# A change to a kernel

A Trainium2 kernel in raw Bass. Each change is traced through the code before it is run; then its result is given, and at the end why.

## The inputs

From the reference program:

~~~python
kernel_name = 'mk_seq_preln_d1_jaxref_r4_13ca23'
~~~

The reference program's inputs, by name, type and shape:

~~~text
L0_attn_x: float32 [8, 512, 256]
L0_attn_wq: float32 [256, 256]
L0_attn_wk: float32 [256, 256]
L0_attn_wv: float32 [256, 256]
L0_attn_wo: float32 [256, 256]
L0_attn_wg1: float32 [256, 128]
L0_attn_wg2: float32 [128, 256]
L0_attn_norm_w: float32 [256]
L0_ffn_centroids: float32 [8, 256]
L0_ffn_ln_g: float32 [8, 256]
L0_ffn_ln_b: float32 [8, 256]
L0_ffn_w1: float32 [8, 1024, 256]
L0_ffn_b1: float32 [8, 1024]
L0_ffn_w2: float32 [8, 256, 1024]
L0_ffn_b2: float32 [8, 256]
~~~

## The kernel

This version passes the check below. Parts that the changes do not touch are left out, as marked.

~~~python
from contextlib import ExitStack
from collections import namedtuple
import numpy as np
import concourse.bass as bass
from concourse import mybir
ALU = mybir.AluOpType
ACT = mybir.ActivationFunctionType
F32 = mybir.dt.float32
BF16 = mybir.dt.bfloat16
F32R = mybir.dt.float32r
I32 = mybir.dt.int32
U8 = mybir.dt.uint8
AX_X = mybir.AxisListType.X
P = 128
EPS = 1e-5
Step = namedtuple("Step", "half par of")
def before(s, n):
    v = s.par - n
    return Step(s.half + v // s.of, v % s.of, s.of)
def number(s):
    return s.half * s.of + s.par
def need(eng, sem, per, s, k):
    base = per * s.par + k + 1
    if not isinstance(s.half, int):
        eng.wait_ge(sem, s.half * (s.of * per) + base)
    elif s.of * per * s.half + base > 1:
        eng.wait_ge(sem, s.of * per * s.half + base)
def start_at_one(eng, sems):
    for s in sems:
        eng.sem_inc(s, 1)
def build_program(nc, x, wq, wk, wv, wo, wg1, wg2, norm_w, centroids_t, ln_g, ln_b, w1_t, b1, w2_t, b2, out):
    NSEQ, T, D = x.shape
    G1 = wg1.shape[1]
    E = b2.shape[0]
    F = w1_t.shape[1] // (E * (D // P))
    TJ = T // P
    DC = D // P
# ... lines 38 to 40 left out
    N = NSEQ * T
    NT = N // P
    TILES = NT + E - 1
    TS = TILES + 1
    LEVELS = 7
# ... lines 46 to 57 stand in the diff
            return ctx.enter_context(nc.sbuf_tensor(name, shape, dt))
        def sem(name):
            return ctx.enter_context(nc.semaphore(name))
        w2_sb = sb("w2_sb", [P, E * FC * D], F32)
        PHASE1_AB = 24576
        ARENA = 33808
        arena_at = nc.sbuf_base
        arena = sb("arena", [P, ARENA], F32)
        class Layout:
            def __init__(self, at, end):
                self.at, self.end = at, end
            def take(self, n):
                self.at += n
                assert self.at <= self.end, (self.at, self.end)
                return arena[:, self.at - n:self.at]
            def take_rounded(self, name, n):
                self.take(n)
                return nc.alloc_sbuf_tensor_at(name, [P, n], F32R, offset=arena_at + 4 * (self.at - n))[:, :]
        lay = Layout(0, PHASE1_AB)
# ... lines 77 to 94 left out
        lay = Layout(PHASE1_AB, ARENA)
        o_sb = lay.take(TJ * D)
        o_t = lay.take(DC * T)
        x_res = lay.take(TJ * D)
# ... lines 99 to 104 stand in the diff
        w1_now = [lay3.take(DC * F) for _ in range(SLOTS)]
        lay3 = Layout(PHASE1_AB, ARENA)
# ... lines 107 to 137 stand in the diff
        ones = sb("ones", [P, P], F32)
        masks = sb("masks", [P, LEVELS * NCH * HALF], U8)
        y_out = [k_mix[i // 2][:, i % 2 * D:(i % 2 + 1) * D] for i in range(SLOTS)]
# ... lines 141 to 162 stand in the diff
        var_eps = {n: sb(f"{n}_vareps", [P, (2 if n == "u" else 1) * TJ], F32) for n in "xou"}
        rstd = {n: sb(f"{n}_rstd", [P, (2 if n == "u" else 1) * TJ], F32) for n in "xou"}
        shift = {n: sb(f"{n}_shift", [P, (2 if n == "u" else 1) * TJ], F32) for n in "xou"}
        neg_mean = {n: sb(f"{n}_neg_mean", [P, TJ], F32) for n in "xou"}
        base_scale = sb("base_scale", [P, TJ], F32)
        bank_a = [ctx.enter_context(nc.psum_tensor(f"bank_a{i}", [P, 512], F32)) for i in range(2)]
        bank_l = [ctx.enter_context(nc.psum_tensor(f"bank_l{i}", [P, 512], F32)) for i in range(2)]
        bank_b = [ctx.enter_context(nc.psum_tensor(f"bank_b{i}", [P, 512], F32)) for i in range(2)]
        bank_c = [ctx.enter_context(nc.psum_tensor(f"bank_c{i}", [P, 512], F32)) for i in range(2)]
# ... lines 172 to 181 left out
        s_const = sem("constants_ready")
# ... lines 183 to 187 left out
        s_ve = {n: sem(f"{n}_var_eps") for n in "xou"}
        s_rstd = {n: sem(f"{n}_rstd_ready") for n in "xou"}
        s_shift = {n: sem(f"{n}_shift_ready") for n in "xou"}
        s_neg = {n: sem(f"{n}_neg_mean_ready") for n in "xou"}
        s_bscale = sem("base_scale_ready")
# ... lines 193 to 195 left out
        s_tp = sem("xn_transposed")
        s_xnt = sem("xnt_ready")
        s_kz = sem("kz_done")
# ... lines 199 to 201 left out
        s_qz = sem("qz_done")
        s_qs = sem("q_sigmoid_ready")
        s_q = sem("q_ready")
        s_g1z = sem("g1z_done")
        s_g1 = sem("g1_ready")
        s_vz = sem("vz_done")
        s_v = sem("v_ready")
        s_gz = sem("gatez_done")
        s_gate = sem("gate_ready")
        s_qk = sem("qk_ready")
        s_tree = sem("decay_tree")
        s_q0 = sem("q0_ready")
        s_dz = sem("diag_summed")
        s_at0 = sem("attn_diag_set")
        s_lev = sem("level_scores")
# ... lines 217 to 219 left out
        s_k7 = sem("k_transposed")
        s_kt = sem("k_tok_ready")
        s_kv = sem("kv_done")
        s_state = sem("state_ready")
        s_o = sem("o_done")
        s_og = sem("o_gated")
        s_on = sem("on_ready")
        s_ot = sem("on_transposed")
        s_ont = sem("ont_ready")
        s_y = sem("proj_done")
        s_x1 = sem("x1_ready")
        s_t2 = sem("x1_transposed")
        s_x1t = sem("x1t_ready")
        s_affz = sem("aff_done")
        s_best = sem("best_ready")
        s_aff = sem("aff_ready")
# ... lines 236 to 248 stand in the diff
        s_h = sem("h_done")
        s_hb = sem("h_biased")
        s_hr = sem("h_ready")
# ... lines 252 to 258 stand in the diff
            return buf.rearrange("p (j d) -> p j d", d=w)
        def tree(buf, l):
            n = H * T
            at = 0 if l == 0 else 2 * n - (2 * n >> l)
# ... lines 263 to 269 left out
        PAIR = 4 * P
# ... lines 271 to 275 left out
        def chunk(buf, h, c, which):
            at = (h * TJ // 2 + c // 2) * PAIR + which[c % 2]
# ... lines 278 to 302 left out
        def need_apart(eng, sem, per, s, k):
            need(eng, sem, per, s, k)
            eng.sem_inc(s_held, 1)
        def column(buf, t):
# ... lines 307 to 322 stand in the diff
                a = Step(i // 2, i % 2, 2)
                step(a if i < NSEQ else None, before(a, 1) if 0 < i <= NSEQ else None, before(a, 2) if i > 1 else None,
                     before(a, -1) if i + 1 < NSEQ else None)
            for i in range(NSEQ + 2):
                at(i)
        def rounds(eng, turn):
            for i in range(SLOTS):
                turn(Step(0, i, SLOTS))
            with eng.Fori(1, LAST - 1) as r:
                for i in range(SLOTS):
                    turn(Step(r, i, SLOTS))
            for i in range((LAST - 1) * SLOTS, TILES):
                turn(Step(i // SLOTS, i % SLOTS, SLOTS))
        def exists(t):
            return not isinstance(t.half, int) or number(t) < TILES
        @block.sync
        def _(sp):
# ... lines 340 to 353 left out
            def step(a, b, c, nxt):
                if nxt is not None and b is not None:
                    need_apart(sp, s_xn, TJ, b, TJ)
                    sp.dma_start(tiles(x_sb[nxt.par]), seq_rows(x_t, nxt)).then_inc(s_x[nxt.par], 16)
                if b is not None:
                    need_apart(sp, s_x1, 2, b, 0)
                    sp.dma_start(tiles(x_res), seq_rows(x_t, b)).then_inc(s_xres, 16)
                if c is not None:
# ... lines 362 to 364 left out
                    sp.dma_start(seq_rows(rows_t, c), tiles(row_sb, RW)).then_inc(s_row_out, 16)
            pipeline(sp, step)
            need(sp, s_y, 2, Step(NSEQ // 2 - 1, 1, 2), 2)
            sp.wait_ge(s_row_out, 16 * NSEQ + 16)
            sp.dma_start(b2_sb, b2.rearrange("e f -> (e f)").partition_broadcast(P)).then_inc(s_b2, 16)
            def turn(t):
                p = t.par
# ... lines 372 to 382 stand in the diff
                made += 1
                ins.then_inc(s_setup, 1)
                pool.wait_ge(s_setup, made)
            own(pool.memset(ident[:, :], 0.0))
            own(pool.affine_select(out=ident[:, :], in_=ident[:, :], compare_op=ALU.not_equal, fill=1.0, base=0,
                                   pattern=[[-1, P]], channel_multiplier=1))
            pool.memset(minus_half[:, :], -0.5)
            own(pool.memset(ones[:, :], 1.0))
# ... lines 391 to 396 stand in the diff
                for side in range(2):
                    pool.wait_ge(s_setup, made + 1 + side * 2 * LEVELS)
                    for l in range(LEVELS):
                        h = 2 ** l
                        for odd in range(2):
                            at = (2 * l + odd) * HALF
                            view = mask_f[:, at:at + HALF].rearrange("p (n h) -> p n h", h=h)
                            sign = -1 if side else 1
                            pool.affine_select(out=view, in_=view, compare_op=ALU.is_ge, fill=0.0,
                                               base=(1 + odd) * h - 1 if side else -odd * h,
                                               pattern=[[-sign * 2 * h, HALF // h], [0, h]],
                                               channel_multiplier=sign).then_inc(s_setup, 1)
                pool.wait_ge(s_setup, made + 1 + 4 * LEVELS)
                pool.sem_inc(s_mask, 1)
            def norm(n, s):
# ... lines 412 to 415 left out
                pool.tensor_tensor(rstd[n][:, :], var_eps[n][:, :], minus_half[:, 0:TJ], ALU.pow).then_inc(s_rstd[n], 1)
                need(pool, s_rstd[n], 1, s, 1)
                need(pool, s_neg[n], 1, s, 1)
                pool.tensor_tensor(shift[n][:, :], neg_mean[n][:, :], rstd[n][:, :], ALU.mult).then_inc(s_shift[n], 1)
            def double_norm(s):
                need_apart(pool, s_mom["u"], TJ, s, TJ)
                pool.tensor_scalar(neg_mean["u"][:, :], mom["u"][:, :, 0], -1.0, None, ALU.mult).then_inc(s_neg["u"], 1)
                pool.tensor_scalar(var_eps["u"][:, 0:TJ], mom["u"][:, :, 1], EPS, None, ALU.add).then_inc(s_ve["u"], 1)
                pool.tensor_scalar(var_eps["u"][:, TJ:2 * TJ], mom["u"][:, :, 1], 1.0 + EPS, EPS * EPS, ALU.mult,
                                   ALU.add).then_inc(s_ve["u"], 1)
                need(pool, s_ve["u"], 2, s, 2)
                pool.tensor_tensor(rstd["u"][:, :], var_eps["u"][:, :], minus_half[:, :], ALU.pow).then_inc(s_rstd["u"], 1)
                need(pool, s_rstd["u"], 1, s, 1)
                need(pool, s_neg["u"], 1, s, 1)
                pool.tensor_tensor(shift["u"][:, :].rearrange("p (two j) -> p two j", two=2),
# ... lines 431 to 440 stand in the diff
                if a is not None:
                    dec = decay[a.par]
                    need(pool, s_f0, H, a, H)
                    need(pool, s_state, 5, before(a, 2), 5)
                    for l in range(1, LEVELS + 1):
# ... lines 446 to 448 left out
                        pool.tensor_tensor(tree(dec, l), two[:, :, 0], two[:, :, 1], ALU.mult).then_inc(s_tree, 1)
# ... lines 450 to 452 left out
                    pool.tensor_tensor(split_chunks(qk), split_chunks(q_raw), keys(kq[a.par]), ALU.mult).then_inc(s_qk, 1)
# ... lines 454 to 461 left out
                if a is not None:
                    need(pool, s_o, 2, before(a, 2), 2)
                    pool.tensor_tensor(queries(kq[a.par]), q_raw.rearrange("p (m s) -> p m s", s=2 * P),
                                       tree(dec, 0).rearrange("p (m s) -> p m s", s=2 * P), ALU.mult).then_inc(s_q0, 1)
# ... lines 466 to 506 stand in the diff
        def _(act):
            start_at_one(act, [s_mix, s_xn, s_f, s_on, s_xnt, s_k, s_qs, s_g1, s_v, s_gate, s_kt, s_ont, s_x1t, s_alpha, s_zn, s_base, s_xl, s_hr])
            act.dma_start(wg1_sb.rearrange("p (c n) -> p c n", c=DC), wg1.rearrange("(c p) n -> p c n", p=P)).then_inc(s_wvg, 16)
# ... lines 510 to 513 left out
            def mix(b, l, h):
# ... lines 515 to 517 left out
                for odd in range(2):
                    if l > 0:
                        need(act, s_up, 2 * H * LEVELS, b, 2 * (H * (l - 1) + h) + odd + 1)
                    copy(mixed_to(k_mix[l % 2], h, l, odd), mixed_from(kq[b.par], h, l, odd)).then_inc(s_mix, 1)
# ... lines 522 to 596 left out
                def of(s, f, *args):
                    if s is not None:
                        f(s, *args)
# ... lines 600 to 638 left out
                        o_norm(b, j)
                of(c, rows_of)
                of(c, alphas)
# ... lines 642 to 648 stand in the diff
                need(act, s_h, 2, before(t, 2), 2)
                for i in range(DC):
                    act.activation(xl_t[t.par % 2][:, i * P:(i + 1) * P], bank_b[0][:, i * P:(i + 1) * P], ACT.Identity,
                                   bias=b_col[:, bass.ds(e * DC + i, 1)], scale=g_col[:, bass.ds(e * DC + i, 1)]).then_inc(s_xl, 1)
# ... lines 653 to 658 left out
            def turn(t):
                relu(t)
                if exists(before(t, -2)):
                    gains(before(t, -2))
            act.wait_ge(s_row_out, 16 * NSEQ + 16)
            gains(Step(0, 0, SLOTS))
            gains(Step(0, 1, SLOTS))
# ... lines 666 to 672 stand in the diff
                    need(pe, s_q0, 1, b, 1)
                need(pe, s_mix, 2 * H * LEVELS, b, 2 * (H * l + h + 1))
                need(pe, s_pick, 2 * LEVELS, b, 2 * max(l - 1, 0))
# ... lines 676 to 678 left out
                ins.then_inc(s_lev, 1)
            def transposes(a, i):
# ... lines 681 to 684 left out
                m.then_inc(s_tp, 1)
# ... lines 686 to 746 left out
            def outputs(b, half, between=None):
                need(pe, s_pick, 2 * LEVELS, b, 2 * LEVELS)
                need(pe, s_state, 5, b, 5)
                for c in (2 * half, 2 * half + 1):
                    for h in range(H):
# ... lines 752 to 758 left out
                        if (c % 2, h) == (1, H - 1):
                            m.then_inc(s_o, 1)
                        if between is not None:
                            between(2 * (c * H + h))
                            between(2 * (c * H + h) + 1)
            def o_transposes(c, i):
                if i == 0:
# ... lines 766 to 771 stand in the diff
                m.then_inc(s_ot, 1)
            def out_proj(c, half, j):
                need(pe, s_ont, DC, c, DC)
# ... lines 775 to 778 left out
                if j == 1:
                    m.then_inc(s_y, 1)
            def x1_transposes(c):
                need(pe, s_x1, 2, c, 2)
                for i in range(DC):
                    for j in range(TJ):
                        m = pe.transpose(bank_c[i][:, j * P:(j + 1) * P], tiles(x1)[:, j, i * P:(i + 1) * P], ident[:, :])
                    m.then_inc(s_t2, 1)
            def affinity(c, n):
                j, i = n // DC, n % DC
                if n == 0:
                    need(pe, s_x1t, DC, c, DC)
                m = pe.matmul(bank_c[0][:, j * E:(j + 1) * E], x1_t[:, i * T + j * P:i * T + (j + 1) * P],
# ... lines 792 to 797 stand in the diff
                        f(s, *args)
                if b is not None and isinstance(b.half, int) and number(b) == 0:
                    pe.wait_ge(s_wo, DC)
# ... lines 801 to 845 left out
                if a is None:
                    of(b, outputs, 0)
                    of(b, outputs, 1)
# ... lines 849 to 854 stand in the diff
                of(a, diagonal, 0)
                if b is not None:
# ... lines 857 to 876 stand in the diff
                need(pe, s_xl, DC, t, 0)
                for i in range(DC):
                    m = pe.transpose(bank_b[0][:, i * P:(i + 1) * P], gathered[p][:, i * P:(i + 1) * P], ident[:, :])
                m.then_inc(s_zt, 1)
            def up(t):
                need(pe, s_xl, DC, t, DC)
                pe.wait_ge(s_w1[t.par], t.half * 16 + 16)
                for k in range(FC):
# ... lines 885 to 889 left out
                    if k % 4 == 3:
                        m.then_inc(s_h, 1)
            def down(t):
# ... lines 893 to 895 left out
                for k in range(FC):
                    if k % 4 == 0:
                        need(pe, s_hr, 2, t, k // 4 + 1)
# ... lines 899 to 905 stand in the diff
            pe.wait_ge(s_w2, 16 * E)
            def turn(t):
                if exists(before(t, -1)):
                    up(before(t, -1))
                if exists(before(t, -2)):
                    z_transposes(before(t, -2))
                down(t)
            rounds(pe, turn)
# ... lines 914 to 920 stand in the diff
            def moments(n, s):
                need(dve, s_shift[n], 1, s, 0)
                for j in range(TJ):
# ... lines 924 to 928 left out
            def x_stats(a):
                dve.wait_ge(s_x[a.par], a.half * 16 + 16)
# ... lines 931 to 940 left out
            def pick(b, l):
# ... lines 942 to 945 left out
                for odd in range(2):
# ... lines 947 to 949 left out
                    dve.copy_predicated(picked(attn_t[b.par], l, odd), mask, scores.rearrange("p m (n h) -> p m n h", h=2 ** l)).then_inc(s_pick, 1)
            def attn_diagonal(a, h):
                need(dve, s_o, 2, before(a, 2), 2)
                need(dve, s_dz, H, a, h + 1)
                dve.tensor_tensor(attn_t[a.par][:, h * T:(h + 1) * T].rearrange("p (n t) -> p n t", t=P),
                                  bank_a[1 - h][:, :].rearrange("p (n t) -> p n t", t=P),
                                  ident[:, :].unsqueeze(1).broadcast_to([P, TJ, P]), ALU.mult).then_inc(s_at0, 1)
# ... lines 957 to 969 stand in the diff
                dve.scalar_tensor_tensor(out=cent, in0=bank_c[0][:, 0:E].unsqueeze(1).broadcast_to([P, DC, E]), scalar=-1.0 / D,
                                         in1=cent, op0=ALU.mult, op1=ALU.add).then_inc(s_cent, 1)
            def decays(a, h):
                need(dve, s_f, H, a, h + 1)
                f = tree(decay[a.par], 0)[:, h * T:(h + 1) * T]
                dve.scalar_tensor_tensor(out=f, in0=f, scalar=0.5, in1=f, op0=ALU.is_equal,
                                         op1=ALU.subtract).then_inc(s_f0, 1)
            def q_mult(a, h):
                need(dve, s_qs, H, a, h + 1)
                dve.tensor_tensor(q_raw[:, h * T:(h + 1) * T], bank_a[h][:, :], q_raw[:, h * T:(h + 1) * T],
                                  ALU.mult).then_inc(s_q, 1)
            def residual(c, half):
                need(dve, s_y, 2, c, half + 1)
                if half == 0:
                    dve.wait_ge(s_xres, number(c) * 16 + 16)
# ... lines 985 to 1012 left out
            def step(a, b, c, nxt):
                def of(s, f, *args):
                    if s is not None:
                        f(s, *args)
# ... lines 1017 to 1024 left out
                    of(b, gating, 1)
                def level(l):
                    of(b, update, l, 0)
                    if l > 0:
# ... lines 1029 to 1034 stand in the diff
                    moments("o", c)
                level(1)
                level(2)
                of(nxt, x_stats)
# ... lines 1039 to 1058 left out
                if a is None:
                    of(b, states)
                    of(b, output)
                    if b is not None:
                        need(dve, s_og, 2, b, 2)
# ... lines 1064 to 1074 stand in the diff
                                    mask_f.rearrange("p (l s) -> p l s", s=HALF).unsqueeze(2).broadcast_to([P, 2 * LEVELS, PAIRS, HALF])).then_inc(s_mask, 1)
                    dve.wait_ge(s_mask, 2)
            x_stats(Step(0, 0, 2))
            dve.wait_ge(s_wo_in, 32)
            for i in range(DC):
                dve.tensor_scalar(wo_sb[:, i * D:(i + 1) * D], wo_sb[:, i * D:(i + 1) * D], norm_col[:, i:i + 1], None,
                                  ALU.mult).then_inc(s_wo, 1)
            pipeline(dve, step)
            done = 0
            def own(ins):
                nonlocal done
# ... lines 1086 to 1157 stand in the diff
                need(dve, s_hr, 2, t, 0)
                need(dve, s_h, 2, t, n + 1)
                b = b1_col[:, bass.ds(e * FC + n * FC // 2, FC // 2)]
                dve.tensor_tensor(h_sb[:, n * 512:(n + 1) * 512].rearrange("p (k t) -> p k t", t=P),
                                  bank_a[n][:, :].rearrange("p (k t) -> p k t", t=P),
                                  b.unsqueeze(2).broadcast_to([P, FC // 2, P]), ALU.add).then_inc(s_hb, 1)
            def finish(t):
# ... lines 1165 to 1168 left out
                dve.tensor_tensor(y_sb, bank_c[p % 2][:, 0:D], b2_sb[:, bass.ds(e * D, D)], ALU.add).then_inc(s_yb, 1)
                need(dve, s_yb, 1, t, 1)
                if not isinstance(t.half, int) or t.half > 0:
                    dve.wait_ge(s_out[p], t.half * 16)
                dve.scalar_tensor_tensor(out=y_out[p], in0=y_sb, scalar=gathered[p][:, 2 * D:2 * D + 1],
                                         in1=gathered[p][:, D:2 * D], op0=ALU.mult, op1=ALU.add).then_inc(s_yo, 1)
            def turn(t):
                one = before(t, -1) if exists(before(t, -1)) else None
                if one is not None:
                    bias_h(one, 0)
                if not isinstance(t.half, int) or number(t) > 0:
                    finish(before(t, 1))
                if one is not None:
                    bias_h(one, 1)
# ... lines 1183 to 1186 left out
def kernel(**inputs):
# ... lines 1188 to 1196 left out
    E, F, D = g["ffn_w1"].shape
# ... lines 1198 to 1215 left out
~~~

## The check

Each version is built for the chip and then run in the instruction-level simulator with its race detector on. The run must end, and the outputs must be finite and agree with the reference within bounds. A version can fail by a data race, a semaphore race, a deadlock, NaN or inf, wrong values, a read of memory that it has not written, or a refusal by the build. The simulator fills memory that was never written with NaN and refuses most reads of bytes that still belong to an earlier tile. The race detector takes semaphore waits and drains, with what follows from them, as order. Queue order serves between TensorE's matmuls and transposes, except in the row-tile case below; on another engine it does not order a compute instruction's write after an earlier compute instruction's read, whatever the distance. It also counts as data races, when nothing orders them, two engines on one PSUM bank and 32-partition quadrant, reads included; two matmuls from different row tiles of one tiling mode into one bank and quadrant; and two Pool instructions in which different Q7 cores both read or both write the same 16 partitions, the cores being counted from each operand's start partition. A wait on an engine's compute instruction covers its earlier compute instructions. Most reads of SBUF or PSUM bytes last written under another tensor's name are refused, padding included.

## Change 1, to the kernel above

~~~diff
--- before.py
+++ after.py
@@ -46,12 +46,13 @@
     HALF = P // 2
     QSCALE = (2.0 * P) ** -0.5
     RW = 2 * D + 1
-    SKIP = 2 * N
+    REGION = N
     SLOTS = 4
     PAIRS = NCH // 2
     LAST = (TILES - 1) // SLOTS
     assert D == 2 * P and T == 4 * P and G1 == P and NSEQ % 2 == 0 and E == 8
     rows = nc.dram_tensor("routed_rows", (N, RW), F32, kind="Internal").ap()
+    listed = nc.dram_tensor("rows_by_expert", (E * REGION, 1), I32, kind="Internal").ap()
     ctx = ExitStack()
     with ctx:
         def sb(name, shape, dt):
@@ -99,6 +100,7 @@
         x1 = lay.take(TJ * D)
         x1_t = lay.take(DC * T)
         wo_sb = lay.take(DC * D)
+        lay2 = Layout(lay.at, ARENA - (TJ * RW + 4))
         row_sb = Layout(ARENA - (TJ * RW + 4), ARENA).take(TJ * RW + 4)[:, 0:TJ * RW]
         mask_f = x1[:, 0:LEVELS * 2 * HALF]
         lay3 = Layout(0, PHASE1_AB)
@@ -107,31 +109,22 @@
         gathered = [lay3.take(RW + 3)[:, 0:RW] for _ in range(SLOTS)]
         h_sb = lay3.take(F)
         h_act = lay3.take(F)
-        lay2 = Layout(PHASE1_AB, ARENA)
-        WIDE = NT * E
-        aff_max = lay2.take(NT)
-        is_max = lay2.take(WIDE)
-        first = lay2.take(NT)
-        onehot = lay2.take(WIDE)
-        count_e = lay2.take(WIDE)
-        cum_e = lay2.take(WIDE)
-        place = is_max
-        slot = lay2.take(NT)
+        earlier = lay2.take(P)
+        is_max = lay2.take(TJ * E)
+        first = lay2.take(TJ)
+        hot = lay2.take(E * (TJ + 1))
+        upto = lay2.take(E * (TJ + 1))
+        carry = lay2.take(E * (TJ + 1))
+        place = lay2.take(TJ * E)
+        slot_f = lay2.take(NT)
         slot_i = lay2.take(NT).bitcast(I32)
-        hi_i = lay2.take(NT).bitcast(I32)
-        lo_i = lay2.take(NT).bitcast(I32)
-        hi_f = lay2.take(NT)
-        lo_f = lay2.take(NT)
-        small = lay2.take(12 * E)
+        ids = lay2.take(NT).bitcast(I32)
+        region_e = lay2.take(E)
+        small = lay2.take(10 * E)
         ntile_i = lay2.take(2 * E).bitcast(I32)
         ge_f = lay2.take(TS * E)
-        texp_f = lay2.take(TS)
-        slot_f = lay2.take(4 * TS)
-        lo_hot = lay2.take(NT * P // 2).bitcast(BF16)
-        hi_hot = lay2.take(NT * 3 * TS // 2).bitcast(BF16)
-        hot = hi_hot.rearrange("p (t k s) -> p t k s", k=3, s=TS)
-        wide = [P, NT, TS]
-        iota_r = lay2.take(P)
+        by_ge = lay2.take(TS * E)
+        per_tile = lay2.take(7 * TS)
         k_mix = [sb(f"k_mix{i}", [P, PAIRS * P], F32)[:, :] for i in range(2)]
         b2_sb = Layout(max(lay2.at, lay3.at), ARENA).take(E * D)
         ident = sb("ident", [P, P], F32)
@@ -141,22 +134,19 @@
         over_masks = masks[:, :].bitcast(F32)
         xl_t = [over_masks[:, i * DC * P:(i + 1) * DC * P] for i in range(2)]
         y_sb = over_masks[:, 2 * DC * P:2 * DC * P + D]
-        not_below = over_masks[:, 2 * DC * P + D:2 * DC * P + D + P]
         norm_col = sb("norm_col", [P, DC], F32)
         cent_sb = sb("cent_sb", [P, DC * E], F32)
         g_col = sb("g_col", [P, E * DC], F32)
         b_col = sb("b_col", [P, E * DC], F32)
         b1_col = sb("b1_col", [P, E * FC], F32)
-        aff = sb("aff", [P, NT * E], F32)
+        aff = sb("aff", [P, TJ * E], F32)
         iota_e = sb("iota_e", [P, E], F32)
         iota_t = sb("iota_t", [P, TS], F32)
         iota_p = sb("iota_p", [P, 1], F32)
         minus_half = sb("minus_half", [P, 2 * TJ], F32)
         tile_expert = sb("tile_expert", [P, TS], I32)
         take_idx = sb("take_idx", [P, TS], I32)
-        put_idx = sb("put_idx", [P, TS], I32)
-        take_now = sb("take_now", [P, SLOTS], I32)
-        put_now = sb("put_now", [P, SLOTS], I32)
+        id_of = sb("id_of", [P, TS], I32)
         aff_best = sb("aff_best", [P, TJ], F32)
         stat = {n: sb(f"{n}_stat", [P, TJ, 6], F32) for n in "xou"}
         mom = {n: sb(f"{n}_mom", [P, TJ, 2], F32) for n in "xou"}
@@ -236,13 +226,15 @@
         s_alpha = sem("alpha_ready")
         s_base = sem("base_ready")
         s_zn = sem("zn_ready")
-        s_r = sem("route_step")
-        s_rank = sem("ranks_done")
-        s_hot = sem("onehots_ready")
-        s_hot_t = sem("onehots_times_tile_ready")
-        s_inv = sem("inverse_done")
+        s_route = sem("row_slots_step")
+        s_rank = sem("rows_ranked")
+        s_slot = sem("row_slots_ready")
+        s_sloti = sem("row_slots_integer")
+        s_total = sem("rows_counted")
+        s_r = sem("tile_table_step")
         s_idx = sem("indices_ready")
-        s_take = sem("take_idx_ready")
+        s_listed = sem("rows_listed")
+        s_ids = [sem(f"ids_gathered{i}") for i in range(SLOTS)]
         s_rows = [sem(f"rows_gathered{i}") for i in range(SLOTS)]
         s_zt = sem("z_transposed")
         s_xl = sem("xl_ready")
@@ -252,7 +244,6 @@
         s_ye = sem("y_done")
         s_yb = sem("y_biased")
         s_yo = sem("y_ready")
-        s_put = sem("put_idx_ready")
         s_out = [sem(f"rows_out{i}") for i in range(SLOTS)]
         s_mask = sem("mask_made")
         def tiles(buf, w=D):
@@ -307,16 +298,14 @@
             if isinstance(t.half, int):
                 return buf[:, number(t):number(t) + 1]
             return buf[:, bass.ds(number(t), 1)]
-        def aff_of(c):
-            if isinstance(c.half, int):
-                return aff[:, number(c) * TJ * E:(number(c) + 1) * TJ * E]
-            return aff[:, bass.ds(number(c) * (TJ * E), TJ * E)]
+        def by_e(ap, n=TJ):
+            return ap.rearrange("p (j e) -> p j e", e=E)
+        hot5 = hot.rearrange("p (e j) -> p e j", e=E)
+        upto5 = upto.rearrange("p (e j) -> p e j", e=E)
         def expert_of(t):
             if isinstance(t.half, int):
                 return tile_expert[0:1, number(t):number(t) + 1]
             return tile_expert[0:1, bass.ds(number(t), 1)]
-        def ones_wide():
-            return ones[:, 0:1].broadcast_to([P, WIDE])
         block = ctx.enter_context(nc.Block())
         def pipeline(eng, step):
             def at(i):
@@ -372,11 +361,11 @@
                 e = sp.value_load(expert_of(t), min_val=0, max_val=E - 1)
                 need(sp, s_h, 2, before(t, SLOTS), 2)
                 sp.dma_start(w1_now[p], w1_t[:, bass.ds(e * (DC * F), DC * F)]).then_inc(s_w1[p], 16)
-            sp.wait_ge(s_idx, 3)
+            sp.wait_ge(s_idx, 2)
             rounds(sp, turn)
         @block.gpsimd
         def _(pool):
-            start_at_one(pool, [*s_ve.values(), *s_neg.values(), *s_rstd.values(), *s_shift.values(), s_tree, s_qk, s_q0, s_bscale, s_take, s_put])
+            start_at_one(pool, [*s_ve.values(), *s_neg.values(), *s_rstd.values(), *s_shift.values(), s_sloti, s_tree, s_qk, s_q0, s_bscale])
             made = 0
             def own(ins):
                 nonlocal made
@@ -391,6 +380,15 @@
             pool.iota(iota_e[:, :], pattern=[[1, E]], base=0, channel_multiplier=0, allow_small_or_imprecise_dtypes=True)
             pool.iota(iota_t[:, :], pattern=[[1, TS]], base=0, channel_multiplier=0, allow_small_or_imprecise_dtypes=True)
             own(pool.iota(iota_p[:, :], pattern=[[0, 1]], base=0, channel_multiplier=1, allow_small_or_imprecise_dtypes=True))
+            pool.iota(ids, pattern=[[P, NT]], base=0, channel_multiplier=1)
+            pool.iota(region_e, pattern=[[REGION, E]], base=0, channel_multiplier=0, allow_small_or_imprecise_dtypes=True)
+            pool.memset(earlier, 1.0)
+            pool.memset(carry, 1.0)
+            own(pool.memset(upto, 0.0))
+            own(pool.affine_select(out=earlier, in_=earlier, compare_op=ALU.is_gt, fill=0.0, base=0,
+                                   pattern=[[1, P]], channel_multiplier=-1))
+            own(pool.memset(carry.rearrange("p (e j) -> p e j", e=E)[:, :, 0], 0.0))
+            own(pool.tensor_copy(upto5[0:1, :, TJ], region_e[0:1, :]))
             pool.sem_inc(s_const, 1)
             def make_masks():
                 pool.memset(mask_f, 1.0).then_inc(s_setup, 1)
@@ -431,10 +429,21 @@
                                    neg_mean["u"][:, :].unsqueeze(1).broadcast_to([P, 2, TJ]),
                                    rstd["u"][:, :].rearrange("p (two j) -> p two j", two=2), ALU.mult).then_inc(s_shift["u"], 1)
                 pool.tensor_scalar(base_scale[:, :], rstd["u"][:, 0:TJ], 1.0, None, ALU.add).then_inc(s_bscale, 1)
+            def list_rows(c):
+                n = number(c)
+                need(pool, s_slot, 2, c, 2)
+                pool.tensor_copy(slot_i[:, n * TJ:(n + 1) * TJ], slot_f[:, n * TJ:(n + 1) * TJ]).then_inc(s_sloti, 1)
+                need_apart(pool, s_sloti, 1, c, 1)
+                for j in range(TJ):
+                    t = n * TJ + j
+                    pool.indirect_dma_start(out=listed, out_offset=bass.IndirectOffsetOnAxis(ap=slot_i[:, t:t + 1], axis=0),
+                                            in_=ids[:, t:t + 1], in_offset=None).then_inc(s_listed, 16)
             def step(a, b, c, nxt):
                 if c is not None and b is not None:
                     need(pool, s_on, TJ, c, 0)
                     norm("o", c)
+                if c is not None and number(c) > 0:
+                    list_rows(before(c, 1))
                 if nxt is not None:
                     need(pool, s_xn, TJ, nxt, 0)
                     norm("x", nxt)
@@ -466,41 +475,35 @@
             norm("x", Step(0, 0, 2))
             make_masks()
             pipeline(pool, step)
-            pool.wait_ge(s_aff, NSEQ + 1)
-            made += 1 + 4 * LEVELS
-            own(pool.iota(iota_r, pattern=[[1, P]], base=0, channel_multiplier=0, allow_small_or_imprecise_dtypes=True))
-            own(pool.memset(not_below, 0.0))
-            own(pool.affine_select(out=not_below, in_=not_below, compare_op=ALU.is_gt, fill=-1.0, base=0,
-                                   pattern=[[1, P]], channel_multiplier=-1))
-            pool.sem_inc(s_const, 1)
-            pool.wait_ge(s_hot, 1)
-            pool.tensor_tensor(hot[:, :, 2, :], hot[:, :, 0, :], iota_t[:, 0:NT].unsqueeze(2).broadcast_to(wide),
-                               ALU.mult).then_inc(s_hot_t, 1)
+            list_rows(Step(NSEQ // 2 - 1, 1, 2))
+            pool.wait_ge(s_listed, 16 * NT)
             pool.wait_ge(s_row_out, 16 * NSEQ + 16)
-            pool.wait_ge(s_idx, 3)
-            def gather(t):
-                p = t.par
-                need(pool, s_yo, 1, before(t, SLOTS), 1)
-                pool.tensor_copy(take_now[:, p:p + 1], column(take_idx, t)).then_inc(s_take, 1)
-                need_apart(pool, s_take, 1, t, 1)
+            pool.wait_ge(s_idx, 2)
+            def fetch_ids(n):
+                pool.indirect_dma_start(out=id_of[:, n:n + 1], out_offset=None, in_=listed,
+                                        in_offset=bass.IndirectOffsetOnAxis(ap=take_idx[:, n:n + 1], axis=0)).then_inc(s_ids[n % SLOTS], 16)
+            def gather(n):
+                p = n % SLOTS
+                pool.wait_ge(s_ids[p], 16 * (n // SLOTS) + 16)
+                need(pool, s_yo, 1, Step(n // SLOTS - 1, p, SLOTS), 1)
                 pool.indirect_dma_start(out=gathered[p], out_offset=None, in_=rows,
-                                        in_offset=bass.IndirectOffsetOnAxis(ap=take_now[:, p:p + 1], axis=0)).then_inc(s_rows[p], 16)
-            def scatter(t):
-                p = t.par
-                if not isinstance(t.half, int) or t.half > 0:
-                    pool.wait_ge(s_out[p], t.half * 16)
-                pool.tensor_copy(put_now[:, p:p + 1], column(put_idx, t)).then_inc(s_put, 1)
-                need_apart(pool, s_put, 1, t, 1)
-                need_apart(pool, s_yo, 1, t, 1)
-                pool.indirect_dma_start(out=out, out_offset=bass.IndirectOffsetOnAxis(ap=put_now[:, p:p + 1], axis=0),
+                                        in_offset=bass.IndirectOffsetOnAxis(ap=id_of[:, n:n + 1], axis=0)).then_inc(s_rows[p], 16)
+            def scatter(n):
+                p = n % SLOTS
+                need(pool, s_yo, 1, Step(n // SLOTS, p, SLOTS), 1)
+                pool.indirect_dma_start(out=out, out_offset=bass.IndirectOffsetOnAxis(ap=id_of[:, n:n + 1], axis=0),
                                         in_=y_out[p], in_offset=None, bounds_check=N - 1, oob_is_err=False).then_inc(s_out[p], 16)
-            for p in range(SLOTS):
-                gather(Step(0, p, SLOTS))
-            def turn(t):
-                if exists(before(t, -SLOTS)):
-                    gather(before(t, -SLOTS))
-                scatter(t)
-            rounds(pool, turn)
+            for n in range(SLOTS):
+                fetch_ids(n)
+            for n in range(SLOTS):
+                gather(n)
+                fetch_ids(n + SLOTS)
+            for n in range(TILES):
+                if n + SLOTS < TILES:
+                    gather(n + SLOTS)
+                if n + 2 * SLOTS < TILES:
+                    fetch_ids(n + 2 * SLOTS)
+                scatter(n)
             for p in range(SLOTS):
                 pool.wait_ge(s_out[p], 16 * ((TILES - p + SLOTS - 1) // SLOTS))
         @block.scalar
@@ -642,7 +645,7 @@
             x_norm(Step(0, 0, 2))
             pipeline(act, step)
             act.wait_ge(s_small, 64)
-            act.wait_ge(s_idx, 3)
+            act.wait_ge(s_idx, 2)
             def gains(t):
                 e = act.value_load(expert_of(t), min_val=0, max_val=E - 1)
                 need(act, s_zt, 1, t, 1)
@@ -666,7 +669,7 @@
             rounds(act, turn)
         @block.tensor
         def _(pe):
-            start_at_one(pe, [s_tp, s_kz, s_qz, s_g1z, s_vz, s_gz, s_dz, s_lev, s_k7, s_kv, s_o, s_ot, s_y, s_t2, s_affz, s_zt, s_h, s_ye])
+            start_at_one(pe, [s_tp, s_kz, s_qz, s_g1z, s_vz, s_gz, s_dz, s_lev, s_k7, s_kv, s_o, s_ot, s_y, s_t2, s_affz, s_rank, s_zt, s_h, s_ye])
             def level(b, l, h):
                 buf = kq[b.par]
                 if l == 0:
@@ -766,6 +769,7 @@
                     need(pe, s_aff, 1, c, 0)
                 else:
                     need(pe, s_x1t, DC, c, 0)
+                    need(pe, s_slot, 2, c, 0)
                 for j in range(TJ):
                     need(pe, s_on, TJ, c, TJ if i else j + 1)
                     m = pe.transpose(bank_c[i][:, j * P:(j + 1) * P], tiles(o_sb)[:, j, i * P:(i + 1) * P], ident[:, :])
@@ -792,6 +796,11 @@
                               cent_sb[:, i * E:(i + 1) * E], start=(i == 0), stop=(i == DC - 1))
                 if n == DC * TJ - 1:
                     m.then_inc(s_affz, 1)
+            def ranks(c):
+                need(pe, s_route, 6, c, 6)
+                need(pe, s_x1t, DC, c, DC)
+                pe.matmul(bank_c[1][:, 0:E * TJ], earlier, hot5[:, :, 1:TJ + 1], start=True, stop=False)
+                pe.matmul(bank_c[1][:, 0:E * TJ], ones[:, :], upto5[:, :, 0:TJ], start=False, stop=True).then_inc(s_rank, 1)
             def step(a, b, c, nxt):
                 def of(s, f, *args):
                     if s is not None:
@@ -849,6 +858,7 @@
                     of(c, x1_transposes)
                     for n in range(DC * TJ):
                         of(c, affinity, n)
+                    of(c, ranks)
                     return
                 of(c, x1_transposes)
                 of(a, gate_proj, 1)
@@ -857,20 +867,11 @@
                     outputs(b, 0, None if c is None else lambda n: affinity(c, n))
                 of(a, diagonal, 1)
                 of(b, outputs, 1)
+                of(c, ranks)
             pe.wait_ge(s_const, 1)
             pe.wait_ge(s_wqk, 32)
             pipeline(pe, step)
-            pe.wait_ge(s_r, 5)
-            pe.wait_ge(s_const, 2)
-            pe.matmul(bank_a[0][:, 0:WIDE], not_below, onehot, start=True, stop=True)
-            pe.matmul(bank_a[1][:, 0:WIDE], ones[:, :], onehot, start=True, stop=True).then_inc(s_rank, 1)
-            for g in range(4):
-                pe.wait_ge(s_hot, g + 3)
-                pe.wait_ge(s_hot_t, 1)
-                for t in range(g * NT // 4, (g + 1) * NT // 4):
-                    m = pe.matmul(bank_b[1][:, 0:3 * TS], lo_hot[:, t * P:(t + 1) * P], hi_hot[:, t * 3 * TS:(t + 1) * 3 * TS],
-                                  start=(t == 0), stop=(t == NT - 1))
-            m.then_inc(s_inv, 1)
+            pe.matmul(bank_a[0][:, 0:E], ones[:, :], upto5[:, :, TJ], start=True, stop=True).then_inc(s_total, 1)
             def z_transposes(t):
                 p = t.par
                 pe.wait_ge(s_rows[p], t.half * 16 + 16)
@@ -899,7 +900,7 @@
                     m = pe.matmul(bank_c[p][:, 0:D], h_act[:, k * P:(k + 1) * P], w2_sb[:, bass.ds(e * (FC * D) + k * D, D)],
                                   start=(k == 0), stop=(k == FC - 1))
                 m.then_inc(s_ye, 1)
-            pe.wait_ge(s_idx, 3)
+            pe.wait_ge(s_idx, 2)
             z_transposes(Step(0, 0, SLOTS))
             z_transposes(Step(0, 1, SLOTS))
             up(Step(0, 0, SLOTS))
@@ -914,7 +915,7 @@
         @block.vector
         def _(dve):
             start_at_one(dve, [*s_stat.values(), *s_mom.values(), s_f0, s_q, s_up, s_pick, s_state, s_og,
-                               s_x1, s_at0, s_aff, s_best, s_hb, s_yb, s_yo])
+                               s_x1, s_at0, s_aff, s_best, s_route, s_slot, s_hb, s_yb, s_yo])
             def sums(n, src, js):
                 for j in js:
                     dve.bn_stats(stat[n][:, j, :], tiles(src)[:, j]).then_inc(s_stat[n], 1)
@@ -957,13 +958,38 @@
             def affinities(c):
                 need(dve, s_rstd["u"], 1, c, 1)
                 need(dve, s_affz, 1, c, 1)
-                dve.tensor_tensor(aff_of(c).rearrange("p (j e) -> p j e", e=E),
-                                  bank_c[0][:, 0:TJ * E].rearrange("p (j e) -> p j e", e=E),
+                dve.tensor_tensor(by_e(aff[:, :]), by_e(bank_c[0][:, 0:TJ * E]),
                                   rstd["u"][:, 0:TJ].unsqueeze(2).broadcast_to([P, TJ, E]), ALU.mult).then_inc(s_aff, 1)
                 need(dve, s_aff, 1, c, 1)
                 need(dve, s_alpha, 1, c, 0)
-                dve.tensor_reduce(aff_best[:, :], aff_of(c).rearrange("p (j e) -> p j e", e=E), AX_X,
-                                  ALU.max).then_inc(s_best, 1)
+                dve.tensor_reduce(aff_best[:, :], by_e(aff[:, :]), AX_X, ALU.max).then_inc(s_best, 1)
+            def route(c):
+                def over_e(ap):
+                    return ap.unsqueeze(2).broadcast_to([P, TJ, E])
+                def over_j(ap):
+                    return ap.unsqueeze(1).broadcast_to([P, TJ, E])
+                need(dve, s_best, 1, c, 1)
+                dve.tensor_tensor(by_e(is_max), by_e(aff[:, :]), over_e(aff_best[:, :]), ALU.is_equal).then_inc(s_route, 1)
+                need(dve, s_route, 6, c, 1)
+                dve.scalar_tensor_tensor(out=by_e(is_max), in0=by_e(is_max), scalar=-float(E), in1=over_j(iota_e[:, :]),
+                                         op0=ALU.mult, op1=ALU.add).then_inc(s_route, 1)
+                need(dve, s_route, 6, c, 2)
+                dve.tensor_reduce(first, by_e(is_max), AX_X, ALU.min).then_inc(s_route, 1)
+                need(dve, s_rank, 1, c, 0)
+                need(dve, s_slot, 2, c, 0)
+                dve.tensor_copy(hot5[:, :, 0], upto5[:, :, TJ]).then_inc(s_route, 1)
+                need(dve, s_route, 6, c, 3)
+                dve.scalar_tensor_tensor(out=hot5[:, :, 1:TJ + 1].rearrange("p e j -> p j e"), in0=over_j(iota_e[:, :]),
+                                         scalar=-float(E), in1=over_e(first), op0=ALU.add, op1=ALU.is_equal).then_inc(s_route, 1)
+                need(dve, s_route, 6, c, 5)
+                dve.tensor_tensor_scan(out=upto, data0=carry, data1=hot, initial=0.0, op0=ALU.mult, op1=ALU.add).then_inc(s_route, 1)
+            def slots(c):
+                n = number(c)
+                need(dve, s_rank, 1, c, 1)
+                dve.tensor_tensor(by_e(place), bank_c[1][:, 0:E * TJ].rearrange("p (e j) -> p j e", e=E),
+                                  hot5[:, :, 1:TJ + 1].rearrange("p e j -> p j e"), ALU.mult).then_inc(s_slot, 1)
+                need(dve, s_slot, 2, c, 1)
+                dve.tensor_reduce(slot_f[:, n * TJ:(n + 1) * TJ], by_e(place), AX_X, ALU.add).then_inc(s_slot, 1)
             def centre():
                 dve.wait_ge(s_csum, 1)
                 cent = cent_sb[:, :].rearrange("p (c e) -> p c e", e=E)
@@ -1029,6 +1055,8 @@
                         of(b, pick, l - 1)
                     of(b, update, l, 1)
                 level(0)
+                if c is not None and number(c) > 0:
+                    slots(before(c, 1))
                 if c is not None and b is not None:
                     need(dve, s_og, 2, c, 2)
                     sums("o", o_sb, (2, 3))
@@ -1064,11 +1092,13 @@
                         sums("o", o_sb, (2, 3))
                         moments("o", b)
                     of(c, affinities)
+                    of(c, route)
                     return
                 of(b, states)
                 if b is not None and c is None:
                     centre()
                 output(b, c, a)
+                of(c, route)
                 if b is None:
                     dve.wait_ge(s_mask, 1)
                     dve.tensor_copy(masks[:, :].rearrange("p (l m s) -> p l m s", m=PAIRS, s=HALF),
@@ -1086,72 +1116,41 @@
                 done += 1
                 ins.then_inc(s_r, 1)
                 dve.wait_ge(s_r, done)
-            def te(ap):
-                return ap.rearrange("p (t e) -> p t e", e=E)
-            def over_t(ap):
-                return ap.unsqueeze(1).broadcast_to([P, NT, E])
-            def over_e(ap):
-                return ap.unsqueeze(2).broadcast_to([P, NT, E])
-            dve.wait_ge(s_aff, NSEQ + 1)
-            dve.wait_ge(s_zn, TJ * NSEQ + 1)
-            dve.wait_ge(s_base, TJ * NSEQ + 1)
-            own(dve.tensor_reduce(aff_max, te(aff[:, :]), AX_X, ALU.max))
-            own(dve.tensor_tensor(te(is_max), te(aff[:, :]), over_e(aff_max), ALU.is_equal))
-            own(dve.scalar_tensor_tensor(out=te(is_max), in0=te(is_max), scalar=-float(E), in1=over_t(iota_e[:, :]),
-                                         op0=ALU.mult, op1=ALU.add))
-            own(dve.tensor_reduce(first, te(is_max), AX_X, ALU.min))
-            own(dve.scalar_tensor_tensor(out=te(onehot), in0=over_t(iota_e[:, :]), scalar=-float(E), in1=over_e(first),
-                                         op0=ALU.add, op1=ALU.is_equal))
-            own(dve.memset(small[:, 0:1], 0.0))
-            dve.wait_ge(s_rank, 1)
-            own(dve.tensor_copy(count_e.rearrange("p (e t) -> p t e", e=E), te(bank_a[1][:, 0:WIDE])))
-            own(dve.tensor_tensor_scan(out=cum_e, data0=ones_wide(), data1=count_e, initial=0.0, op0=ALU.mult, op1=ALU.add))
-            prior = small[:, 0:E]
-            upto = small[:, 1:E + 1]
-            n_e = small[:, 2 * E:3 * E]
-            nt_e = small[:, 4 * E:5 * E]
-            t_upto = small[:, 5 * E:6 * E]
-            off = small[:, 6 * E:7 * E]
-            own(dve.tensor_copy(upto, cum_e.rearrange("p (e t) -> p e t", e=E)[:, :, NT - 1]))
-            own(dve.tensor_tensor(n_e, upto, prior, ALU.subtract))
+            def over_tiles(ap):
+                return ap.unsqueeze(1).broadcast_to([P, TS, E - 1])
+            def table(ap):
+                return ap[:, 0:TS * (E - 1)].rearrange("p (s e) -> p s e", e=E - 1)
+            slots(Step(NSEQ // 2 - 1, 1, 2))
+            end_e, n_e, nt_e, t_upto, at_e, last_e, d_at, d_last, row_at = (small[:, i * E:(i + 1) * E] for i in range(9))
+            number_1, picked_e, sum_at, sum_last, row, last_row = (per_tile[:, i * TS:(i + 1) * TS] for i in range(6))
+            dve.wait_ge(s_total, 1)
+            own(dve.tensor_copy(end_e, bank_a[0][:, 0:E]))
+            own(dve.tensor_tensor(n_e, end_e, region_e, ALU.subtract))
             own(dve.tensor_scalar(ntile_i[:, 0:E], n_e, float(P - 1), None, ALU.add))
             own(dve.tensor_scalar(ntile_i[:, E:2 * E], ntile_i[:, 0:E], 7, None, ALU.arith_shift_right))
             own(dve.tensor_copy(nt_e, ntile_i[:, E:2 * E]))
             own(dve.tensor_tensor_scan(out=t_upto, data0=ones[:, 0:E], data1=nt_e, initial=0.0, op0=ALU.mult, op1=ALU.add))
-            own(dve.tensor_tensor(off, t_upto, nt_e, ALU.subtract))
-            own(dve.scalar_tensor_tensor(out=off, in0=off, scalar=float(P), in1=prior, op0=ALU.mult, op1=ALU.subtract))
-            own(dve.tensor_tensor(te(place), te(bank_a[0][:, 0:WIDE]), cum_e.rearrange("p (e t) -> p t e", e=E), ALU.add))
-            own(dve.tensor_tensor(te(place), te(place), over_t(off), ALU.add))
-            own(dve.tensor_tensor(place, place, onehot, ALU.mult))
-            own(dve.tensor_reduce(slot, te(place), AX_X, ALU.add))
-            own(dve.tensor_copy(slot_i, slot))
-            own(dve.tensor_scalar(hi_i, slot_i, 7, None, ALU.arith_shift_right))
-            own(dve.tensor_scalar(lo_i, slot_i, P - 1, None, ALU.bitwise_and))
-            own(dve.tensor_copy(hi_f, hi_i))
-            own(dve.tensor_copy(lo_f, lo_i))
-            dve.tensor_tensor(hot[:, :, 0, :], iota_t[:, :].unsqueeze(1).broadcast_to(wide), hi_f.unsqueeze(2).broadcast_to(wide),
-                              ALU.is_equal).then_inc(s_hot, 1)
-            dve.wait_ge(s_hot, 1)
-            dve.tensor_scalar(hot[:, :, 1, :], hot[:, :, 0, :], iota_p[:, 0:1], None, ALU.mult).then_inc(s_hot, 1)
-            dve.wait_ge(s_const, 2)
-            lo3 = lo_hot.rearrange("p (t r) -> p t r", r=P)
-            for g in range(4):
-                n = NT // 4
-                dve.tensor_tensor(lo3[:, g * n:(g + 1) * n], iota_r.unsqueeze(1).broadcast_to([P, n, P]),
-                                  lo_f[:, g * n:(g + 1) * n].unsqueeze(2).broadcast_to([P, n, P]), ALU.is_equal).then_inc(s_hot, 1)
-            own(dve.tensor_tensor(ge_f[:, 0:TS * (E - 1)].rearrange("p (s e) -> p s e", e=E - 1),
-                                  iota_t[:, :].unsqueeze(2).broadcast_to([P, TS, E - 1]),
-                                  t_upto[:, 0:E - 1].unsqueeze(1).broadcast_to([P, TS, E - 1]), ALU.is_ge))
-            own(dve.tensor_reduce(texp_f, ge_f[:, 0:TS * (E - 1)].rearrange("p (s e) -> p s e", e=E - 1), AX_X, ALU.add))
-            dve.tensor_copy(tile_expert[:, :], texp_f).then_inc(s_idx, 1)
-            dve.wait_ge(s_inv, 1)
-            own(dve.tensor_copy(slot_f[:, 0:3 * TS], bank_b[1][:, 0:3 * TS]))
-            own(dve.scalar_tensor_tensor(out=slot_f[:, 3 * TS:4 * TS], in0=slot_f[:, 2 * TS:3 * TS], scalar=float(P),
-                                         in1=slot_f[:, TS:2 * TS], op0=ALU.mult, op1=ALU.add))
-            own(dve.tensor_scalar(slot_f[:, 0:TS], slot_f[:, 0:TS], -float(SKIP), float(SKIP), ALU.mult, ALU.add))
-            dve.tensor_copy(take_idx[:, :], slot_f[:, 3 * TS:4 * TS]).then_inc(s_idx, 1)
-            dve.tensor_tensor(put_idx[:, :], slot_f[:, 0:TS], slot_f[:, 3 * TS:4 * TS], ALU.add).then_inc(s_idx, 1)
-            dve.wait_ge(s_idx, 3)
+            own(dve.tensor_scalar(number_1, iota_t[:, :], 1.0, t_upto[:, E - 1:E], ALU.add, ALU.min))
+            own(dve.tensor_tensor(table(ge_f), number_1.unsqueeze(2).broadcast_to([P, TS, E - 1]), over_tiles(t_upto[:, 0:E - 1]),
+                                  ALU.is_gt))
+            own(dve.tensor_reduce(picked_e, table(ge_f), AX_X, ALU.add))
+            dve.tensor_copy(tile_expert[:, :], picked_e).then_inc(s_idx, 1)
+            own(dve.tensor_tensor(at_e, nt_e, t_upto, ALU.subtract))
+            own(dve.scalar_tensor_tensor(out=at_e, in0=at_e, scalar=float(P), in1=region_e, op0=ALU.mult, op1=ALU.add))
+            own(dve.tensor_tensor(d_at[:, 0:E - 1], at_e[:, 1:E], at_e[:, 0:E - 1], ALU.subtract))
+            own(dve.tensor_tensor(d_last[:, 0:E - 1], end_e[:, 1:E], end_e[:, 0:E - 1], ALU.subtract))
+            own(dve.tensor_scalar(last_e[:, 0:1], end_e[:, 0:1], -1.0, None, ALU.add))
+            own(dve.tensor_scalar(row_at[:, 0:1], at_e[:, 0:1], -float(P), None, ALU.add))
+            own(dve.tensor_tensor(row_at[:, 1:2], row_at[:, 0:1], iota_p[:, 0:1], ALU.add))
+            own(dve.tensor_tensor(table(by_ge), table(ge_f), over_tiles(d_at[:, 0:E - 1]), ALU.mult))
+            own(dve.tensor_reduce(sum_at, table(by_ge), AX_X, ALU.add))
+            own(dve.tensor_tensor(table(by_ge), table(ge_f), over_tiles(d_last[:, 0:E - 1]), ALU.mult))
+            own(dve.tensor_reduce(sum_last, table(by_ge), AX_X, ALU.add))
+            own(dve.scalar_tensor_tensor(out=row, in0=number_1, scalar=float(P), in1=sum_at, op0=ALU.mult, op1=ALU.add))
+            own(dve.tensor_scalar(row, row, row_at[:, 1:2], None, ALU.add))
+            own(dve.tensor_scalar(last_row, sum_last, last_e[:, 0:1], None, ALU.add))
+            dve.tensor_tensor(take_idx[:, :], row, last_row, ALU.min).then_inc(s_idx, 1)
+            dve.wait_ge(s_idx, 2)
             dve.wait_ge(s_b2, 16)
             def bias_h(t, n):
                 e = dve.value_load(expert_of(t), min_val=0, max_val=E - 1)
~~~

### Trace

1. Hunks in order.
 - Constants: `SKIP` out, `REGION = N`, DRAM `listed` of (E*REGION, 1) I32.
 - Layout: `lay2` now begins at `lay.at`, ends before `row_sb`, and holds `earlier`, `hot`, `upto`, `carry`, `place`, `slot_f/slot_i/ids`, the small tables, `by_ge`, `per_tile`. `aff` shrinks to TJ*E; `id_of` replaces `put_idx`, `take_now`, `put_now`.
 - Semaphores: `s_route`, `s_slot`, `s_sloti`, `s_total`, `s_listed`, four `s_ids` added; `s_hot`, `s_hot_t`, `s_inv`, `s_take`, `s_put` removed. `s_idx` waits go from 3 to 2.
 - Pool: constants in arena, `list_rows` per sequence, static tail of `fetch_ids/gather/scatter`.
 - PE: `ranks` into `bank_c[1]`, a guard in `o_transposes`, a total in `bank_a[0]`.
 - DVE: `route`, `slots`, a new tile table.

2. Space. D=256, T=512, TJ=4, DC=2, RW=513. From 24576, five 1024-word takes and `wo_sb` of 512 put `lay.at` at 30208. `row_sb` starts at 33808-2056 = 31752, leaving 1544 words. Takes: 128+32+4+40+40+40+32 = 316, then 3NT, 104, and 23(NT+8), in all 604+26NT. The input list has `L0_attn_x` as [8, 512, 256], so NSEQ=8 and NT=32. NT=32 gives 1436, ending at 31644. For NT=40 the old takes alone were about 7904 and with `b2_sb` (2048) exceeded 9232, so the passing version bounds NT (NSEQ even) at 32. `b2_sb` ends at 33692, below 33808. It overlays `row_sb`, whose last read is awaited by `sp.wait_ge(s_row_out, 16 * NSEQ + 16)`.

3. Can later buffers overwrite the tables? `lay3` restarts at 24576: `gathered` 2064 words, then `h_sb` and `h_act`; `s_h` firing at k%4==3 twice gives FC=8, F=1024, ending at 28688. `lay2` starts at 30208, so `ids` and `region_e`, written early, survive phase one and two. Names: everything is a slice or bitcast of `arena`, so no other tensor name owns those bytes.

4. Constants on Pool. `iota ids` gives t*128+p. Plain `iota`/`memset` calls are covered by `own(pool.memset(upto, 0.0))`. `affine_select` with -p+i > 0 keeps 1 for i>p, an exclusive rank matrix. `carry` has zero at j=0 after its memset is awaited. `upto5[0:1, :, TJ]` receives region starts on partition 0 only. PE has `s_const`; DVE is covered by `dve.wait_ge(s_mask, 2)` in its first step, since Pool raises `s_mask` after all of this. The old second `s_const` waits left with their increments.

5. Does `route` order its own reuse? Six increments per c; the semaphore starts at 1. Operation 4 copies prior `upto` total into `hot5[:, :, 0]` after `need(dve, s_rank, 1, c, 0)` and `need(dve, s_slot, 2, c, 0)`, so the previous PE and DVE reads of `hot` are over. Operation 5 waits for 3 (`first`), the scan waits for 5. For c=1, the wait `6, c, 1` is 8, which includes the previous scan. `aff` and `aff_best` are read by operation 1, awaited through the same count, before the next `affinities`. `place` is rewritten in `slots(c)` after `route(c)` awaited the previous reduce. All write-after-read cases have a wait.

6. Arithmetic of ranks. The scan resets at each expert, since `carry` is 0 at j=0; upto[j] is prior plus hits before j. `earlier` times `hot5[:, :, 1:5]` adds hits at lower partitions, the ones matmul sums `upto5[:, :, 0:4]`. The slot is region_e + exclusive rank, distinct for each row. Both matmuls cover the same 32 columns of `bank_c[1]`, the first with `start=True`, so accumulation follows the Trainium skill's PSUM page. The moving operand is [P,8,4] onto a flat 32-column output; the sizes match, and the Trainium skill does not say that the shapes must.

7. `bank_c[1]` between engines. `ranks` waits `s_x1t` DC, so ACT has copied out x1's transpose. `slots(c)` reads the bank in the next step; before PE reuses it, `o_transposes` i=1 waits `need(pe, s_slot, 2, c, 0)`, covering slots(c-1). Could that wait form a cycle? `o_transposes` already needs `s_on`, from moments("o", c), which DVE issues after slots in the ordinary step. At the final step, c=NSEQ-1, DVE reaches slots(NSEQ-2) after `level(0)`, whose work has b None. Other users of the bank in omitted PE lines cannot be checked.

8. Pool order. `norm("o", c)` then `list_rows(before(c, 1))`: DVE emits slots before the moments that norm needs, so no new cycle. `ranks` sits last in the PE step and waits for the DVE route at the end of its step, after `output`; PE's `outputs(b, 1)` and `diagonal(a, 1)` come earlier. `slot_i` is awaited by `need_apart(pool, s_sloti, 1, c, 1)` before the DMAs. `s_listed` is awaited only at its full 16*NT, as the DMA page's shared-semaphore warning requires.

9. Total and table. After the pipeline PE has waited for the last `s_route`; `bank_a[0]` gets end_e = region_e+n_e. DVE reads it before `s_idx` reaches 2, and PE's first `up` follows that wait. For tile s, number_1=min(s+1, t_upto[7]); picked expert counts t_upto[e] < number_1; row = region_e + 128*(s - tiles before e) + p, clamped to end_e-1. Every index hits a written cell of `listed`. `small` uses 9 of 10 slices, `per_tile` 6 of 7. Each `own` waits before the next reuse.

10. Removed waits on `s_zn` and `s_base`. They protected phase-one buffers from the old `lay2`. Now the first overwriters from `o_sb` through `x1` are `gathered`, after Pool's `s_row_out`, `h_sb`, behind PE's `s_h` and through it ACT's `s_row_out`, and `h_act`, which ACT writes after its own `s_row_out`. Closed by `act.wait_ge(s_row_out, 16 * NSEQ + 16)`.

11. Tail counts. gather(0) waits s_ids[0]≥16, then fetch 4 raises it; gather(4) waits 32, then fetch 8. One fetch per semaphore is in flight. For n=3, `Step(-1, 3, 4)` gives -4+5 = 1, no wait. gather(4) waits for tile 0's `s_yo` (2); the last gather is TILES-1, each scatter waits its own `s_yo`. `y_out` reuse is guarded by DVE's `s_out`. No hang appears.

12. Do scatters collide? Padding partitions and spare tiles now repeat real rows, where the old code skipped them out of bounds. Scatter n+1 waits only its `s_yo`, not scatter n, so two spare tiles can write the same `out` rows unordered. The DMA page says one writer's data remains for a repeat in one DMA; every copy here is computed from the same row and expert, so values agree. A detector resolving indirect indices could count it as a race. One treating the whole `out` as written would have refused the old scatters, which were unordered across slots too. This stays open.

13. Weighing. Space, ranks, `bank_c[1]` and the semaphores close. The riskiest new access is the duplicate scatter, with values safe because the copies are identical; the ordering concern is possible, not certain. `bank_c[1]` is closed by `need(pe, s_slot, 2, c, 0)`. The forecast is a pass, with a data race on `out` as the main alternative.

Verdict before the run: it passes the check (chance of passing: 64 in 100).

### Result

The version failed with a data race.

~~~text
RaceCondition: Single-core race (core 0)
WRITE(out) without proper synchronization with prior op WRITE(out) that updates rows_out3 to 144, but this WRITE only waited on rows_out3 >= 128. Both are SDMA packets (numbered per (queue, engine) ring, over the whole run, in the order their producers registered them): prior is packet #145 on SWDGE queue 0 (qPoolDynamic) engine 0; current is packet #146 on SWDGE queue 0 (qPoolDynamic) engine 0: same ring (engine 0), but no packet from #145 up to (not including) #146 carries DMB or WB, and a bit on the later packet itself orders nothing before it. Remedy: DMB or WB on the earlier packet (or on [cut]
Prior Instruction I-1526 :  PL DMACopy out=[dt.float32@out_set:[[256, 4096], [1, 256]]] in=[dt.float32@k_mix1_set+256:[[512, 128], [1, 256]], dt.int32@id_of_set+35:[[40, 128], [1, 1]], R[Pool_val_4095_1524]] queue=qPoolDynamic mode=Copy oob_is_err=False cce_op=AluOpType.bypass single_packet=False ant_dge_precooked=False  update:S[rows_out3]+=16
Current Instruction I-1530 :  PL DMACopy out=[dt.float32@out_set:[[256, 4096], [1, 256]]] in=[dt.float32@k_mix0_set:[[512, 128], [1, 256]], dt.int32@id_of_set+36:[[40, 128], [1, 1]], R[Pool_val_4095_1528]] queue=qPoolDynamic mode=Copy oob_is_err=False cce_op=AluOpType.bypass single_packet=False ant_dge_precooked=False  update:S[rows_out0]+=16
~~~

## Trying a fix

Step 12 found this. Prior I-1526 is tile 35's scatter, raising rows_out3 to 144; current I-1530 is tile 36's, ordered only behind 128. Clamped `number_1` lets both name the same `out` rows. The remedy line is cut. Scatters from tile `NT` onward need their predecessor's completion.

~~~diff
--- before.py
+++ after.py
@@ -504,4 +504,6 @@
                 if n + 2 * SLOTS < TILES:
                     fetch_ids(n + 2 * SLOTS)
+                if n >= NT:
+                    pool.wait_ge(s_out[(n - 1) % SLOTS], 16 * ((n - 1) // SLOTS) + 16)
                 scatter(n)
             for p in range(SLOTS):
~~~

At least `NT` tiles are real, so a repeat starts no earlier than tile `NT`. Tile 36 now waits for rows_out3 at 144, and the waits chain through 38. Each awaited scatter is already issued, and later increments of its semaphore follow the wait, so no deadlock or semaphore race arises. Repeated rows carry equal values. Wrong values, or a later race so far hidden, remain the risk; a pass is likely. Chance of passing: 88 in 100.

The patched version passed the check.

The pass confirms that awaiting the preceding scatter closes the race; nothing was run on a chip. It cures the cross-tile race and gives up overlap among the scatters of tiles 31 to 38, since tile 32 waits for tile 31. Tiles 32 to 35, likely real here, needed no order, though other counts could make them spares. Padding partitions still repeat a row within one DMA, where no wait can go; the place to mend is the scatter's index.

## Why change 1 failed

Two DMAs that write the same bytes are ordered by the first one's completion semaphore; one ring does not order two writes. The rule is in the message and on the DMA page of the Trainium skill. Before the change no repeated write existed: `put_idx` added `SKIP` where no row belonged, and `bounds_check=N - 1` dropped those writes.

On a chip both writes should carry equal bytes, as expert, rows and partition match. By the code either order leaves the right result, so only the checker objects (not run).

The trace in hindsight. Step 12 reached the fault and left it open; step 13 ranked it "possible, not certain". Step 12 asked whether the detector sees indirect indices, and held the answer: the old scatters were equally unordered across slots and passed, so the check cannot count all of `out` as written by each. The detector must resolve rows, and then repeated rows in two unordered scatters are a race. Equal values were taken as a defence, though a race is judged by order alone.

The printed code also makes spare tiles nearly sure. With `NT` at 32, thirty-nine tiles are needed only if the padding of eight experts sums to 39·128 − 4096 = 896 rows, an average of 112 of at most 127 each. With less padding, `number_1` repeats. Step 9's row formula holds for real tiles only: the code multiplies `number_1`, not s + 1, so a spare tile gets the rows of the last real tile again. The patched version keeps these repeated writes and puts the scatters that can hold them across tiles in order.

To carry over. When a change replaces skipped padding indices by clamped, repeated ones in indirect scatters, check whether two scatters in flight can write the same row with no wait on the earlier one's semaphore. Equal data does not answer the race detector.
